# A change to a kernel

A Trainium2 kernel in raw Bass. Each change is traced through the code before it is run; then its result is given, and at the end why.

## The inputs

From the reference program:

~~~python
kernel_name = 'mk_prb_d1_jaxref_r4_e9b5a7'
_drawn_inputs = setup_inputs
def setup_inputs(seed: int=0):
    np.random.seed(seed)
    _w = jnp.asarray
    def _L0_attn_setup():
        import jax, jax.numpy as jnp
        import numpy as np
        D_MODEL = 256
        N_HEAD = 16
        SEQ = 512
        BATCH = 2
        key = jax.random.key(seed)
        x = jax.random.normal(key, (BATCH, SEQ, D_MODEL), dtype=jnp.float32)
        return {'x': x}
    _L0_attn_in = _L0_attn_setup()
    def _L0_ffn_setup():
        import jax, jax.numpy as jnp
        import numpy as np
        LORA_DIM = 16
        LORA_TOKEN_INDEX = 1
        B, S, D, H = (4, 512, 256, 1024)
        key = jax.random.key(seed)
        ks = jax.random.split(key, 6)
        x = jax.random.normal(ks[0], (B, S, D), dtype=jnp.float32)
        W1 = jax.random.normal(ks[1], (H, D), dtype=jnp.float32) * 0.02
        b1 = jnp.zeros((H,), dtype=jnp.float32)
        W2 = jax.random.normal(ks[2], (D, H), dtype=jnp.float32) * 0.02
        b2 = jnp.zeros((D,), dtype=jnp.float32)
        scale = jnp.asarray(0.001, dtype=jnp.float32)
        return {'x': x, 'W1': W1, 'b1': b1, 'W2': W2, 'b2': b2, 'scale': scale}
    _L0_ffn_in = _L0_ffn_setup()
    _d = {'L0_attn_x': _L0_attn_in['x'], 'L0_ffn_W1': _L0_ffn_in['W1'], 'L0_ffn_b1': _L0_ffn_in['b1'], 'L0_ffn_W2': _L0_ffn_in['W2'], 'L0_ffn_b2': _L0_ffn_in['b2'], 'L0_ffn_scale': _L0_ffn_in['scale']}
    _x0 = _d['L0_attn_x']
    _d['L0_attn_x'] = jax.random.normal(jax.random.fold_in(jax.random.key(seed), 1), (8, 1024, 256), dtype=_x0.dtype)
    del _x0
    return _d
def setup_inputs(seed=0):
    import zlib
    import numpy as np
    out = dict(_drawn_inputs(seed))
    spreads = {'L0_ffn_b1': (0.0, 0.313), 'L0_ffn_b2': (0.0, 0.1)}
    factors = {}
    for name, (base, spread) in spreads.items():
        noise = np.random.default_rng([zlib.crc32(name.encode()), seed]).standard_normal(out[name].shape)
        drawn = base * np.exp(spread * noise) if base else spread * noise
        out[name] = jnp.asarray(drawn.astype(out[name].dtype))
    for name, factor in factors.items():
        out[name] = (out[name] * factor).astype(out[name].dtype)
    return out
~~~

## The kernel

This version passes the check below. Parts that the changes do not touch are left out, as marked.

~~~python
from contextlib import ExitStack
import concourse.bass as bass
from concourse import mybir
FP32 = mybir.dt.float32
FP32R = mybir.dt.float32r
FP16 = mybir.dt.float16
I32 = mybir.dt.int32
ALU = mybir.AluOpType
ACT = mybir.ActivationFunctionType
B, S, D, HID = 8, 1024, 256, 1024
P = 128
HEADS, HD = 16, 16
NT = S // P
DT = D // P
MT = HID // P
BANK = 512
GH = 4
GROUPS = HEADS // GH
VW = 32
QSCALE = 1024.0
EXP_SCALE = HD ** -0.5 / QSCALE ** 2
EPS = 1e-5
CHUNK = 512
TB = CHUNK // P
NLORA = 4
HEAD_ROWS = 4 * HD
SLOTS = [
# ... lines 28 to 37 left out
NS = len(SLOTS)
HALF_DONE = (3, NS - 1)
SEQ = NS * GROUPS
ALL = B * SEQ
RING = 3
assert all(sum(n for _, _, n in segs) == BANK for segs in SLOTS)
assert sum(n for segs in SLOTS for _, _, n in segs) == sum(S - P * kb for kb in range(NT))
def columns(i):
    at = 0
    for kb, q0, n in SLOTS[i]:
        yield kb, q0, n, at, q0 == kb * P
        at += n
DIAG = [sum(c[4] for c in columns(i)) for i in range(NS)]
def masks_before(slot):
    return 2 * (slot // NS * sum(DIAG) + sum(DIAG[:slot % NS]))
PAIRS = SEQ // 2
BETWEEN = {
# ... lines 55 to 57 left out
BEHIND = {
# ... lines 59 to 71 left out
    13: [("ffn2", 1, 0, 18, 24)],
    14: [("ffn2", 1, 1, 0, 6)],
    15: [("ffn2", 1, 1, 6, 12)],
    16: [("ffn2", 1, 1, 12, 18)],
    17: [("ffn2", 1, 1, 18, 24)],
}
FIRST_BETWEEN = {**BETWEEN, 1: [("ffn2", 0, 0, 0, 6)], 2: []}
FIRST_BEHIND = {
    **BEHIND,
    0: [("ffn1", 0, 0, MT)],
    1: [("ffn2", 0, 0, 6, 12)],
    2: [("ffn2", 0, 0, 12, 18)],
    3: [("ffn2", 0, 0, 18, 24)],
    4: [("ffn2", 0, 1, 0, 5)],
    5: [("ffn2", 0, 1, 5, 10)],
    6: [("ffn2", 0, 1, 10, 15)],
    7: [("ffn2", 0, 1, 15, 20)],
    8: [("ffn2", 0, 1, 20, 24)],
}
def bursts(b):
    return (1, 10) if b else (0, 10)
FFN2_PASSES = 3 * MT
LN_STATS, LN_RSTD, LN_APPLY, TURN_XN, SPLIT_PAIR, ADD_B2 = 2, 3, (3, 4), (4, 6), (10, 10), (7, 7)
SCALE_ODD, ADD_M1, SPLIT_XT, SPLIT_M1, ADD_M2, COPY_V, SPLIT_M2 = 9, 9, 11, 13, 15, 16, (17, 0)
PIECES = 4
XT_USES = 4
EARLY = (4, 4)
GELUS = 4
def early_before(b, c):
    return sum(EARLY) * b + sum(EARLY[:c])
def between(b, p):
    return (BETWEEN if b else FIRST_BETWEEN).get(p, ())
def behind(b, p):
    return (BEHIND if b else FIRST_BEHIND).get(p, ())
def heads_of(g):
    return slice(2 * GH * (g // 2) + g % 2, 2 * GH * (g // 2 + 1), 2)
def _uses():
    pieces = []
    for b in range(B):
        for p in range(PAIRS):
            for what, *key in (*between(b, p), *behind(b, p)):
                if what == "ffn1":
                    pieces += [(what, b, key[0], m) for m in range(*key[1:])]
                elif key[3] == FFN2_PASSES:
                    pieces.append((what, b, *key[:2]))
    bank, had, end = {}, [0, 0], {}
    for piece in pieces:
        at = piece[-1] % 2
        bank[piece] = at, had[at]
# ... lines 121 to 123 left out
USE = _uses()
assert len(USE) == B * (2 * MT + 2 * DT)
STACK_DMAS = 2 + GH
STORE_DMAS = 3
QUARTERS = P // VW
OUT_DMAS = QUARTERS * DT * 2
def attention_ffn(nc, x, w1t, w2t, b1, b2, scale, out):
    ctx = ExitStack()
    with ctx:
        def sb(name, shape, dt=FP32):
            return ctx.enter_context(nc.sbuf_tensor(name, shape, dt))
        def pb(name, shape):
            return ctx.enter_context(nc.psum_tensor(name, shape, FP32))
        def sem(name):
            return ctx.enter_context(nc.semaphore(name))
        k_dram = nc.dram_tensor("k_dram", [B, HEADS, HD, 2, S], FP16, kind="Internal").ap()
        q_dram = nc.dram_tensor("q_dram", [B, HEADS, HD, 2, 2, S], FP16, kind="Internal").ap()
        xt_dram = nc.dram_tensor("xt_dram", [B, 2, P, NT // 2, DT, QUARTERS, VW], FP32, kind="Internal").ap()
        even_dram = nc.dram_tensor("even_dram", [B, 2 * NLORA, D], FP32, kind="Internal").ap()
# ... lines 143 to 148 left out
        xt = xt_w2[:, :].rearrange("p (t s) -> p t s", t=DT)
        w2 = xt_w2[:, :].rearrange("p (t o) -> p t o", t=MT)
        w1 = sb("w1", [P, DT, HID])
        xt_hi = sb("xt_hi", [P, DT, S], FP32R)
        xt_lo = sb("xt_lo", [P, DT, S], FP32R)
        xt_pair = sb("xt_pair", [P, 2, DT, S], FP16)
        w1_hi = sb("w1_hi", [P, DT, HID], FP32R)
        w1_lo = sb("w1_lo", [P, DT, HID], FP32R)
        w2_hi = sb("w2_hi", [P, MT, D], FP32R)
        w2_lo = sb("w2_lo", [P, MT, D], FP32R)
# ... lines 159 to 162 left out
        even = sb("even", [P, 2 * NLORA, D])
        odd = sb("odd", [P, DT, 2 * NLORA])
# ... lines 165 to 175 left out
        scale_sb = sb("scale_sb", [P, 1])
        scores = pb("scores", [P, 2, 2 * BANK])
        o_ps = pb("o_ps", [P, 2, BANK])
        work = pb("work", [P, 2, BANK])
        consts_in, b1_in = sem("consts_in"), sem("b1_in")
        ident_zero, ident_made, v_ones_made = sem("ident_zero"), sem("ident_made"), sem("v_ones_made")
        x_in = [sem(f"x_in{i}") for i in range(4)]
        acc_in = [sem("acc_in0"), sem("acc_in1")]
        w1_in, w2_in = sem("w1_in"), sem("w2_in")
        turned, turned_out = sem("turned"), sem("turned_out")
        xt_in = [sem("xt_in0"), sem("xt_in1")]
        stacks_in = [sem("stacks_in0"), sem("stacks_in1")]
        even_out, even_in, out_stored = sem("even_out"), sem("even_in"), sem("out_stored")
        xn_half_ready = sem("xn_half_ready")
        first_t, first_hi, first_lo, first_xt = sem("first_t"), sem("first_hi"), sem("first_lo"), sem("first_xt")
        first_rows, first_even = sem("first_rows"), sem("first_even")
        first_xt_late, first_stacks = sem("first_xt_late"), sem("first_stacks")
        sel_zero, sel_made, spread = sem("sel_zero"), sem("sel_made"), sem("spread")
        pair_out = [sem(f"pair_out{t}") for t in range(DT)]
        scores_ready, exp_done, masked, pv_done = sem("scores_ready"), sem("exp_done"), sem("masked"), sem("pv_done")
        o_evac = [sem("o_evac0"), sem("o_evac1")]
        work_ready = sem("work_ready")
        work_free = [sem("work_free0"), sem("work_free1")]
        g_split, m2_added, gelu_early = sem("g_split"), sem("m2_added"), sem("gelu_early")
        w1_ready, w2_ready = sem("w1_ready"), sem("w2_ready")
        xn_ready, pair_ready, xt_split, v_ready = sem("xn_ready"), sem("pair_ready"), sem("xt_split"), sem("v_ready")
# ... lines 202 to 205 left out
        first_bank = [work[:, 0, :], work[:, 1, :], o_ps[:, 0, :], o_ps[:, 1, :]]
        def x_quarter(eng, b, i):
            blocks = slice(NT // 4 * i, NT // 4 * (i + 1))
            eng.dma_start(xn[:, blocks, :], x[b, :, :].rearrange("(t p) d -> p t d", p=P)[:, blocks, :])\
               .then_inc(x_in[i], 16)
        def acc_quarter(eng, b, j):
            eng.dma_start(acc[VW * j:VW * (j + 1), b % 2, :, :, :],
                          x[b, :, :].rearrange("(a r) (t j c) -> j r t a c", r=VW, t=DT, j=QUARTERS)[j]).then_inc(acc_in[b % 2], 16)
        def out_quarter(eng, b, half, t, j):
            rows = slice(BANK // VW * half, BANK // VW * (half + 1))
            eng.dma_start(out[b, :, :].rearrange("(a r) (t j c) -> j r t a c", r=VW, t=DT, j=QUARTERS)[j, :, t, rows, :],
                          acc[VW * j:VW * (j + 1), b % 2, t, rows, :]).then_inc(out_stored, 16)
        def q_part(eng, b, t, part):
            heads = slice(HEADS // DT * t, HEADS // DT * (t + 1))
            eng.dma_start(q_dram[b, heads, :, :, part, :].rearrange("h c a s -> (h c) a s"),
                          xt_pair[:, part, t, :].unsqueeze(1).broadcast_to([P, 2, S])).then_inc(pair_out[t], 16)
        def stacks_half(eng, b, g, h, tok=slice(0, S)):
            rows = slice(HEAD_ROWS * h, HEAD_ROWS * (h + 1))
            n = tok.stop - tok.start
            eng.dma_start(q_stack[rows, g % 2, :, tok],
                          q_dram[b, heads_of(g), :, :, :, tok].rearrange("(u h) c a e s -> h (c a e) u s", h=2)[h])\
               .then_inc(stacks_in[g % 2], 16)
            for u in range(GH // 2):
                eng.dma_start(k_stack[rows, g % 2, u, tok],
                              k_dram[b, heads_of(g), :, :, tok].rearrange("(u h) c a s -> u h (c a) s", h=2)[u, h]
                              .unsqueeze(1).broadcast_to([2 * HD, 2, n])).then_inc(stacks_in[g % 2], 16)
        @block.sync
        def _(sp):
            def load_x(b):
                for i in range(4):
                    x_quarter(sp, b, i)
            def load_acc(b):
                for j in range(QUARTERS):
                    acc_quarter(sp, b, j)
            def store_acc(b, half, t):
                sp.wait_ge(o_added, 2 * (GROUPS * b + 2 * t + 1) + half + 1)
                sp.wait_ge(ffn_added, 2 * DT * b + DT * half + t + 1)
                for j in range(QUARTERS // 2 if (b, half, t) == (B - 1, 1, 1) else QUARTERS):
                    out_quarter(sp, b, half, t, j)
            def load_w1():
                sp.dma_start(w1[:, :, :], w1t.rearrange("(t p) h -> p t h", p=P)).then_inc(w1_in, 16)
            def load_w2():
                sp.dma_start(w2, w2t.rearrange("(t p) o -> p t o", p=P)).then_inc(w2_in, 16)
            def store_even(b):
                sp.dma_start(even_dram[b, :, :], xn[1:1 + 4 * NLORA:2, 0, :]).then_inc(even_out, 16)
            def load_even(b):
                sp.wait_ge(even_out, 16 * b)
                sp.dma_start(even[:, :, :], even_dram[b, :, :].partition_broadcast(P)).then_inc(even_in, 16)
            def store_k(b, t):
                heads = slice(HEADS // DT * t, HEADS // DT * (t + 1))
                sp.wait_ge(pair_ready, DT * b + t + 1)
                sp.dma_start(k_dram[b, heads, :, :, :].rearrange("h c a s -> (h c) a s"),
                             xt_pair[:, :, t, :]).then_inc(pair_out[t], 16)
            def store_heads(b, t):
                store_k(b, t)
                for part in range(2):
                    q_part(sp, b, t, part)
            def load_stacks(b, g):
                sp.wait_ge(pair_out[g // 2], 16 * STORE_DMAS * (b + 1))
                for h in range(2):
                    stacks_half(sp, b, g, h)
            def store_turned(b, half):
                sp.wait_ge(turned, 2 * (b - 1) + half + 1)
                sp.dma_start(xt_dram[b, half, :, :, :, :, :].rearrange("p n t k r -> p (n t k r)"),
                             xn_turned[:, :, :, :, :].rearrange("p n t k r -> p (n t k r)")).then_inc(turned_out, 16)
            def load_xt(b, half):
                sp.wait_ge(turned_out, 16 * (2 * (b - 1) + half + 1))
                for t in range(DT):
                    for k in range(QUARTERS):
                        sp.dma_start(xt[VW * k:VW * (k + 1), t, BANK * half:BANK * (half + 1)],
                                     xt_dram[b, half, :, :, t, k, :].rearrange("(i c) n r -> c n i r", i=QUARTERS))\
                          .then_inc(xt_in[half], 16)
            def scored(slots):
                sp.wait_ge(scores_ready, 2 * slots)
            x_quarter(sp, 0, 0)
            x_quarter(sp, 0, 2)
            load_w1()
            store_k(0, 0)
            q_part(sp, 0, 0, 0)
            sp.wait_ge(pair_out[0], 16 * STORE_DMAS)
            for h in range(2):
                stacks_half(sp, 0, 0, h, slice(BANK, S))
            sp.wait_ge(xt_split, 1)
            load_w2()
            store_heads(0, 1)
            sp.wait_ge(first_stacks, 2)
            load_stacks(0, 1)
            load_acc(0)
            for b in range(B):
                more = b + 1 < B
                if more:
                    sp.wait_ge(v_ready, GROUPS * (b + 1))
                    if b == 0:
                        sp.wait_ge(first_rows, 2)
                    load_x(b + 1)
                    sp.wait_ge(w1_ready, b + 1)
                    load_w1()
                if b:
                    store_acc(b - 1, 1, 1)
                scored(SEQ * b + NS)
                load_stacks(b, 2)
                if more:
# ... lines 308 to 312 left out
                    store_turned(b + 1, 0)
                    sp.wait_ge(m2_added, b + 1)
                    load_even(b + 1)
                store_acc(b, 0, 0)
                if more:
                    store_turned(b + 1, 1)
                    sp.wait_ge(w2_ready, 2 * b + 2)
                    load_xt(b + 1, 0)
                    load_xt(b + 1, 1)
                scored(SEQ * b + 2 * NS)
                load_stacks(b, 3)
                if more:
                    store_heads(b + 1, 0)
                    store_heads(b + 1, 1)
                    sp.wait_ge(xt_split, b + 2)
                    load_w2()
                    scored(SEQ * b + 3 * NS)
                    load_stacks(b + 1, 0)
                store_acc(b, 1, 0)
                store_acc(b, 0, 1)
                if more:
# ... lines 334 to 338 left out
        def _(pool):
# ... lines 340 to 348 left out
            for k in range(2):
                for u in range(GH // 2):
                    one = ident[:, HEAD_ROWS * u:HEAD_ROWS * (u + 1)].rearrange("p (h g c) -> p h g c", h=2, g=2)[:, :, 0, :]
                    for part in range(2):
                        rows = sel[:, k, u, part, :].rearrange("p (h c a e) -> p h c a e", h=2, c=HD, a=2)
                        rows = rows[:, :, :, :, part] if k else rows[:, :, :, part, :]
                        ins = pool.tensor_copy(rows, one.unsqueeze(3).broadcast_to([P, 2, HD, 2]))
            ins.then_inc(sel_made, 1)
            pool.wait_ge(xn_ready, 1)
            for g in range(GROUPS):
# ... lines 359 to 372 left out
        def _(act):
            def exps(slot):
                for half in range(2):
                    act.wait_ge(scores_ready, 2 * slot + half + 1)
                    act.activation(probs[:, slot % RING, 2 * half:2 * half + 2, :].rearrange("p h q -> p (h q)"),
                                   scores[:, half, :], ACT.Exp, scale=EXP_SCALE).then_inc(exp_done, 1)
            def copy_even(half):
                act.wait_ge(first_rows, half + 1)
                act.copy(even[:, NLORA * half:NLORA * (half + 1), :].rearrange("p i d -> p (i d)"),
                         work[:, :, :].rearrange("p a n -> p (a n)"))\
                   .then_inc(first_even, 1)
            def gelus(b, c):
                for m in range(MT):
                    bank, had, end = USE["ffn1", b, c, m]
                    done = MT * (2 * b + c) + m
                    if m < EARLY[c]:
                        act.wait_ge(work_free[bank], had + 1)
                        act.activation(gelu[:, m % GELUS, :], gelu[:, m % GELUS, :], ACT.Gelu,
                                       bias=b1_sb[:, m:m + 1]).then_inc(gelu_early, 1)
                        continue
                    act.wait_ge(work_ready, end + 1)
                    act.wait_ge(g_split, done + 1 - GELUS)
                    act.activation(gelu[:, m % GELUS, :], work[:, bank, :], ACT.Gelu,
                                   bias=b1_sb[:, m:m + 1]).then_inc(work_free[bank], 1)
            x_quarter(act, 0, 1)
            x_quarter(act, 0, 3)
            act.dma_start(scale_sb[:, :], scale.partition_broadcast(P)).then_inc(consts_in, 16)
            act.dma_start(b1_sb[:, :], b1).then_inc(b1_in, 16)
            for j in range(QUARTERS):
                act.dma_start(b2_sb[VW * j:VW * (j + 1), :, :],
                              b2.rearrange("(t j c) -> j t c", t=DT, j=QUARTERS)[j].partition_broadcast(VW))\
                   .then_inc(consts_in, 16)
            for u in range(XT_USES):
                act.wait_ge(first_t, u + 1)
                act.activation(xt_pair[:, 0, u // 2, BANK * (u % 2):BANK * (u % 2 + 1)], first_bank[u], ACT.Copy,
                               scale=QSCALE).then_inc(first_hi, 1)
            act.wait_ge(pair_ready, 1)
            q_part(act, 0, 0, 1)
            act.wait_ge(spread, 1)
            act.copy(k_stack[:, 0, :, 0:BANK], scores[:, 0, :].rearrange("p (u s) -> p u s", u=2)).then_inc(first_stacks, 1)
            for u in range(2):
                act.wait_ge(first_lo, u + 1)
                act.copy(xt[:, 0, BANK * u:BANK * (u + 1)], first_bank[u]).then_inc(first_xt, 1)
            exps(0)
            copy_even(0)
            exps(1)
            copy_even(1)
            act.wait_ge(b1_in, 16)
            for b in range(B):
                for p in range(PAIRS):
                    slot = SEQ * b + 2 * p
                    for ahead in (slot + 2, slot + 3):
                        if ahead < ALL:
                            exps(ahead)
                    if p in bursts(b):
                        gelus(b, bursts(b).index(p))
            act.wait_ge(o_added, 2 * GROUPS * B)
            act.wait_ge(ffn_added, 2 * DT * B)
            for j in range(QUARTERS // 2, QUARTERS):
                out_quarter(act, B - 1, 1, 1, j)
        @block.tensor
        def _(pe):
            def bank_for(*piece):
                bank, had, _ = USE[piece]
                if had:
                    pe.wait_ge(work_free[bank], had)
                return bank
            def scores_of(slot):
                b, g, i = slot // SEQ, slot // NS % GROUPS, slot % NS
                if slot == 0:
                    pe.wait_ge(first_stacks, 2)
                elif slot == 2:
                    pe.wait_ge(stacks_in[0], 16 * STACK_DMAS)
                elif i == 0:
                    pe.wait_ge(stacks_in[g % 2], 16 * STACK_DMAS * (2 * b + g // 2 + 1))
                for half in range(2):
                    if 2 * slot + half >= 2:
                        pe.wait_ge(exp_done, 2 * slot + half - 1)
                    for kb, q0, n, at, _ in columns(i):
                        for h in range(2):
                            rows = slice(HEAD_ROWS * h, HEAD_ROWS * (h + 1))
                            last = pe.matmul(scores[:, half, h * BANK + at:h * BANK + at + n],
                                             k_stack[rows, g % 2, half, kb * P:(kb + 1) * P],
                                             q_stack[rows, g % 2, half, q0:q0 + n], start=at == 0, stop=True,
                                             skip_group_check=True)
                    last.then_inc(scores_ready, 1)
            def times_v(slot):
                b, g, i = slot // SEQ, slot // NS % GROUPS, slot % NS
                if i == 0:
                    pe.wait_ge(v_ready, GROUPS * b + g + 1)
                pe.wait_ge(exp_done, 2 * slot + 2)
                masks = masks_before(slot) + DIAG[i]
                for kb, q0, n, at, diagonal in columns(i):
                    half = q0 // BANK
                    if diagonal:
                        masks += 1
                        pe.wait_ge(masked, masks)
                    if kb == 0 and slot >= NS:
                        pe.wait_ge(o_evac[half], GROUPS * b + g)
                    for j in range(GH):
                        last = pe.matmul(o_ps[VW * j:VW * (j + 1), half, q0 % BANK:q0 % BANK + n],
                                         v_ones[:, kb, heads_of(g).start + 2 * j, :], probs[:, slot % RING, j, at:at + n],
                                         start=kb == 0, stop=True, skip_group_check=True)
                last.then_inc(pv_done, 1)
            def ffn1(b, c, first, until):
                tok = slice(CHUNK * c, CHUNK * (c + 1))
                if c == 0 and first == 0:
                    pe.wait_ge(w1_ready, b + 1)
                    pe.wait_ge(xt_split, b + 1)
                    if b == 0:
                        pe.wait_ge(first_even, 2)
                for m in range(first, until):
                    hid = slice(P * m, P * (m + 1))
                    bank = bank_for("ffn1", b, c, m)
                    passes = [(w, xx, t) for t in range(DT) for w, xx in ((w1_hi, xt_hi), (w1_hi, xt_lo), (w1_lo, xt_hi))]
                    for n, (w, xx, t) in enumerate(passes):
                        last = pe.matmul(work[:, bank, :], w[:, t, hid], xx[:, t, tok],
                                         start=n == 0, stop=n == len(passes) - 1)
                    last.then_inc(work_ready, 1)
            def ffn2(b, c, t, first, until):
                if first == 0 and t == 0:
                    pe.wait_ge(w2_ready, 2 * b + 1)
                bank = bank_for("ffn2", b, c, t) if first == 0 else USE["ffn2", b, c, t][0]
                cols = slice(P * t, P * (t + 1))
                passes = [(gg, w, m) for m in range(MT) for gg, w in ((g_hi, w2_hi), (g_lo, w2_hi), (g_hi, w2_lo))]
                for n in range(first, until):
                    gg, w, m = passes[n]
                    if t == 0 and n % 3 == 0:
                        pe.wait_ge(g_split, MT * (2 * b + c) + m + 1)
                    if t == 0 and n == FFN2_PASSES // 2:
                        pe.wait_ge(w2_ready, 2 * b + 2)
                    last = pe.matmul(work[:, bank, :], w[:, m, cols], gg[:, m, :],
                                     start=n == 0, stop=n == FFN2_PASSES - 1)
                    if (c, t, n) == (1, 1, FFN2_PASSES // 2 - 1):
                        last.then_inc(w2_half_free, 1)
                if until == FFN2_PASSES:
                    last.then_inc(work_ready, 1)
            pe.wait_ge(ident_made, 1)
            for u in range(XT_USES):
                pe.wait_ge(xn_half_ready if u == 0 else xn_ready, 1)
                for t in range(BANK // P):
                    last = pe.transpose(first_bank[u][:, P * t:P * (t + 1)],
                                        xn[:, 4 * (u % 2) + t, P * (u // 2):P * (u // 2 + 1)], ident)
                last.then_inc(first_t, 1)
            pe.wait_ge(sel_made, 1)
            pe.wait_ge(first_lo, 1)
            for k in range(2):
                for u in range(GH // 2):
# ... lines 521 to 523 left out
                last.then_inc(spread, 1)
            def spread_even(half):
                for i in range(NLORA):
                    row = 2 * (NLORA * half + i) + 1
                    last = pe.matmul(work[:, i // 2, D * (i % 2):D * (i % 2 + 1)],
                                     ident[:, row:row + 1].broadcast_to([P, P]), xn[:, 0, :], start=i % 2 == 0, stop=True,
                                     skip_group_check=True)
                last.then_inc(first_rows, 1)
            scores_of(0)
            pe.wait_ge(first_xt, 2)
            spread_even(0)
            scores_of(1)
            pe.wait_ge(first_even, 1)
            spread_even(1)
            for b in range(B):
                for p in range(PAIRS):
                    slot = SEQ * b + 2 * p
                    if slot + 2 < ALL:
                        scores_of(slot + 2)
                    end = (b, p) == (B - 1, PAIRS - 1)
                    if slot == 0:
                        pe.wait_ge(first_xt_late, 2)
                    if not end:
                        times_v(slot)
                        times_v(slot + 1)
                    for what, *arg in between(b, p):
                        ffn2(b, *arg)
                    if slot + 3 < ALL:
# ... lines 552 to 561 left out
        def _(dve):
            links = [0]
            def link(ins):
                links[0] += 1
                ins.then_inc(chain, 1)
                dve.wait_ge(chain, links[0])
            def ln_stats(b):
                for t in range(NT):
                    if t % (NT // 4) == 0:
                        dve.wait_ge(x_in[t // (NT // 4)], 16 * b + 16)
                    ins = dve.bn_stats(stats[:, t, :], xn[:, t, :])
                link(ins)
                for t in range(NT):
                    ins = dve.bn_aggr(mean_var[:, t, :], stats[:, t, :])
                link(ins)
            def ln_rstd():
                link(dve.tensor_scalar(var_eps[:, :, :], mean_var[:, :, 1:2], EPS, None, ALU.add))
                link(dve.tensor_scalar(newton[:, :, :].bitcast(I32), var_eps[:, :, :].bitcast(I32), 1, None,
                                       ALU.logical_shift_right))
                link(dve.tensor_scalar(rstd[:, :, :].bitcast(I32), newton[:, :, :].bitcast(I32), -1.0,
                                       float(0x5F3759DF), ALU.mult, ALU.add))
                for _ in range(3):
                    link(dve.scalar_tensor_tensor(newton[:, :, :], rstd[:, :, :], -0.5, rstd[:, :, :], ALU.mult, ALU.mult))
                    link(dve.tensor_tensor(newton[:, :, :], newton[:, :, :], var_eps[:, :, :], ALU.mult))
                    link(dve.scalar_tensor_tensor(rstd[:, :, :], newton[:, :, :], 1.5, rstd[:, :, :], ALU.add, ALU.mult))
            def ln_apply(half, done):
                for t in range(NT // 2 * half, NT // 2 * (half + 1)):
                    ins = dve.tensor_scalar(xn[:, t, :], xn[:, t, :], mean_var[:, t, 0:1], rstd[:, t, :],
                                            ALU.subtract, ALU.mult)
                if done is not None:
                    ins.then_inc(done, 1)
            def evacuated(*piece):
                bank, had, _ = USE[piece]
                dve.wait_ge(work_free[bank], had + 1)
            def turn_xn(half):
                for n in range(2):
                    blocks = slice(2 * n, 2 * n + 2)
                    ins = dve.transpose(xn_turned[:, blocks, :, :, :].rearrange("p n t k r -> p (n t k r)"),
                                        xn[:, NT // 2 * half + 2 * n:NT // 2 * half + 2 * n + 2, :]
                                        .rearrange("p n d -> p (n d)"))
                ins.then_inc(turned, 1)
            def split_pair(b, t):
                for half in range(2):
                    dve.wait_ge(xt_in[half], 16 * DT * QUARTERS * b)
                dve.wait_ge(pair_out[t], 16 * STORE_DMAS * b)
                link(dve.tensor_scalar(xt_pair[:, 0, t, :], xt[:, t, :], QSCALE, None, ALU.mult))
                dve.scalar_tensor_tensor(xt_pair[:, 1, t, :], xt[:, t, :], QSCALE, xt_pair[:, 0, t, :],
                                         ALU.mult, ALU.subtract).then_inc(pair_ready, 1)
            def split(hi, lo, full, done):
                link(dve.tensor_copy(hi, full))
                dve.tensor_tensor(lo, full, hi.bitcast(FP32), ALU.subtract).then_inc(done, 1)
            def scale_odd(b):
                if b:
                    dve.wait_ge(xt_in[0], 16 * DT * QUARTERS * b)
                rows = xt[:, :, 2:2 + 4 * NLORA:2]
                link(dve.tensor_scalar(odd[:, :, :], rows, scale_sb[:, 0:1], None, ALU.mult))
            def split_pieces(hi, lo, full, done, count=PIECES):
                n = hi.shape[1] // count
                pieces = [slice(n * i, n * (i + 1)) for i in range(count)]
                for cols in pieces:
                    ins = dve.tensor_copy(hi[:, cols], full[:, cols])
                link(ins)
                for cols in pieces:
                    ins = dve.tensor_tensor(lo[:, cols], full[:, cols], hi[:, cols].bitcast(FP32), ALU.subtract)
                ins.then_inc(done, 1)
            def split_xt():
                split_pieces(xt_hi[:, :, :].rearrange("p t s -> p (t s)"), xt_lo[:, :, :].rearrange("p t s -> p (t s)"),
                             xt_w2[:, :], xt_split)
            def copy_v(g):
                dve.tensor_copy(v_ones[:, :, heads_of(g), 0:HD],
                                xn[:, :, :].rearrange("p t (h d) -> p t h d", h=HEADS)[:, :, heads_of(g), :])\
                   .then_inc(v_ready, 1)
            def add_m1(b):
                dve.wait_ge(w1_in, 16 * b + 16)
                if b:
                    dve.wait_ge(even_in, 16 * b)
                else:
                    dve.wait_ge(first_even, 1)
                for t in range(DT):
                    for i in range(NLORA):
                        part = w1[:, t, D * i:D * (i + 1)]
                        ins = dve.scalar_tensor_tensor(part, even[:, i, :], odd[:, t, i:i + 1], part, ALU.mult, ALU.add)
                link(ins)
            def split_m1():
                split_pieces(w1_hi[:, :, :].rearrange("p t h -> p (t h)"), w1_lo[:, :, :].rearrange("p t h -> p (t h)"),
                             w1[:, :, :].rearrange("p t h -> p (t h)"), w1_ready)
            def add_m2(b):
                dve.wait_ge(w2_in, 16 * b + 16)
                if b == 0:
                    dve.wait_ge(first_even, 2)
                step = HID // D
                cols = D // NLORA
                w2_v = w2.rearrange("p (c t) o -> p c t o", t=DT)
                for t in range(DT):
                    for i in range(NLORA):
                        part = w2_v[:, :, t, cols * i:cols * (i + 1)]
                        ins = dve.scalar_tensor_tensor(
                            part, even[:, NLORA + i, :].rearrange("p (a c) -> p c a", c=step),
                            odd[:, t, NLORA + i:NLORA + i + 1], part, ALU.mult, ALU.add)
                ins.then_inc(m2_added, 1)
                dve.wait_ge(m2_added, b + 1)
            def split_m2(half):
                rows = slice(MT // 2 * half, MT // 2 * (half + 1))
                split_pieces(w2_hi[:, rows, :].rearrange("p t o -> p (t o)"), w2_lo[:, rows, :].rearrange("p t o -> p (t o)"),
                             w2[:, rows, :].rearrange("p t o -> p (t o)"), w2_ready, PIECES // 2)
            def add_b2(b, t):
                dve.wait_ge(acc_in[b % 2], 16 * QUARTERS * (b // 2 + 1))
                part = acc[:, b % 2, t, :, :]
                link(dve.tensor_tensor(part, part, b2_sb[:, t, :].unsqueeze(1).broadcast_to([P, S // VW, VW]), ALU.add))
            def evac_o(slot):
                b, g, half = slot // SEQ, slot // NS % GROUPS, HALF_DONE.index(slot % NS)
                dve.wait_ge(pv_done, slot + 1)
                dve.transpose(o_sb[:, :], o_ps[:, half, :]).then_inc(o_evac[half], 1)
                dve.wait_ge(o_evac[half], slot // NS + 1)
                o_t = o_sb[:, :].rearrange("p (a c) -> p a c", c=VW)
                link(dve.reciprocal(rden[:, :, :], o_t[:, :, HD:HD + 1]))
                link(dve.tensor_tensor(o_t[:, :, 0:HD], o_t[:, :, 0:HD],
                                       rden[:, :, :].broadcast_to([P, BANK // VW, HD]), ALU.mult))
                part = acc[:, b % 2, g // 2, BANK // VW * half:BANK // VW * (half + 1), HD * (g % 2):HD * (g % 2 + 1)]
                dve.tensor_tensor(part, part, o_t[:, :, 0:HD], ALU.add).then_inc(o_added, 1)
                dve.wait_ge(o_added, 2 * (slot // NS) + half + 1)
            def add_ffn(b, c, t):
                bank, _, end = USE["ffn2", b, c, t]
                dve.wait_ge(work_ready, end + 1)
                dve.transpose(o_sb[:, :], work[:, bank, :]).then_inc(work_free[bank], 1)
                evacuated("ffn2", b, c, t)
                part = acc[:, b % 2, t, CHUNK // VW * c:CHUNK // VW * (c + 1), :]
                dve.tensor_tensor(part, part, o_sb[:, :].rearrange("p (a c) -> p a c", c=VW), ALU.add)\
                   .then_inc(ffn_added, 1)
                dve.wait_ge(ffn_added, 2 * DT * b + DT * c + t + 1)
            def copy_early(b, c, first, until):
                for m in range(first, min(until, EARLY[c])):
                    bank, _, end = USE["ffn1", b, c, m]
                    dve.wait_ge(work_ready, end + 1)
                    dve.tensor_copy(gelu[:, m % GELUS, :], work[:, bank, :]).then_inc(work_free[bank], 1)
            def split_gelu(b, c):
                for m in range(MT):
                    if m < EARLY[c]:
                        dve.wait_ge(gelu_early, early_before(b, c) + m + 1)
                    else:
                        evacuated("ffn1", b, c, m)
                    split(g_hi[:, m, :], g_lo[:, m, :], gelu[:, m % GELUS, :], g_split)
            dve.wait_ge(v_ones_made, 1)
# ... lines 705 to 708 left out
            for u in range(XT_USES):
                tok = slice(BANK * (u % 2), BANK * (u % 2 + 1))
                dve.wait_ge(first_hi, u + 1)
                ins = dve.scalar_tensor_tensor(xt_pair[:, 1, u // 2, tok], first_bank[u], QSCALE,
                                               xt_pair[:, 0, u // 2, tok], ALU.mult, ALU.subtract)
                ins.then_inc(first_lo, 1)
                if u % 2:
                    dve.wait_ge(first_lo, u + 1)
                    dve.sem_inc(pair_ready, 1)
            dve.wait_ge(consts_in, 16 * (1 + QUARTERS))
            dve.wait_ge(spread, 2)
            dve.tensor_copy(q_stack[:, 0, :, 0:BANK], scores[:, 1, :].rearrange("p (u s) -> p u s", u=2))\
               .then_inc(first_stacks, 1)
            for u in range(2):
                dve.tensor_copy(xt[:, 1, BANK * u:BANK * (u + 1)], first_bank[2 + u]).then_inc(first_xt_late, 1)
            dve.wait_ge(first_xt_late, 2)
            dve.wait_ge(first_xt, 2)
            scale_odd(0)
            split_xt()
            add_m1(0)
            split_m1()
            for b in range(B):
                more = b + 1 < B
                for p in range(PAIRS):
                    slot = SEQ * b + 2 * p
                    end = (b, p) == (B - 1, PAIRS - 1)
                    def evac_slots():
                        for s in (slot, slot + 1):
                            if s % NS in HALF_DONE:
                                evac_o(s)
                    if p == SPLIT_M2[0] and more:
                        dve.wait_ge(w2_half_free, b + 1)
                        split_m2(0)
                    if b == 0 and p == 0:
                        add_m2(0)
                        split_m2(0)
                    if b == 0 and p == 1:
                        for t in range(DT):
                            add_b2(0, t)
                    if p not in bursts(b) and not end:
                        evac_slots()
                    if p == SPLIT_M2[1] and b:
                        split_m2(1)
                    for what, *arg in behind(b, p):
                        if what == "ffn1":
                            copy_early(b, *arg)
                            if arg[2] == MT:
                                split_gelu(b, arg[0])
                        elif arg[3] == FFN2_PASSES:
                            add_ffn(b, *arg[:2])
                    if b == 0 and p == bursts(b)[0]:
                        split_m2(1)
                    if p in bursts(b) or end:
                        evac_slots()
                    if more:
                        if p == LN_STATS:
                            ln_stats(b + 1)
                        if p == LN_RSTD:
# ... lines 767 to 798 left out
def kernel(**inputs):
# ... lines 800 to 811 left out
    args = [nc.dram_tensor(n, a.shape, mybir.dt.from_np(a.dtype), kind="ExternalInput").ap() for n, a in arrays.items()]
    args.append(nc.dram_tensor("out", (B, S, D), FP32, kind="ExternalOutput").ap())
# ... lines 814 to 817 left out
~~~

## The check

Each version is built for the chip and then run in the instruction-level simulator with its race detector on. The run must end, and the outputs must be finite and agree with the reference within bounds. A version can fail by a data race, a semaphore race, a deadlock, NaN or inf, wrong values, a read of memory that it has not written, or a refusal by the build. The simulator fills memory that was never written with NaN and refuses most reads of bytes that still belong to an earlier tile.

## Change 1, to the kernel above

~~~diff
--- before.py
+++ after.py
@@ -75,30 +75,28 @@
     16: [("ffn2", 1, 1, 12, 18)],
     17: [("ffn2", 1, 1, 18, 24)],
 }
+FIRST_AHEAD = [("ffn1", 0, 0, 1)]
 FIRST_BETWEEN = {**BETWEEN, 1: [("ffn2", 0, 0, 0, 6)], 2: []}
 FIRST_BEHIND = {
     **BEHIND,
-    0: [("ffn1", 0, 0, MT)],
+    0: [("ffn1", 0, 1, MT)],
     1: [("ffn2", 0, 0, 6, 12)],
-    2: [("ffn2", 0, 0, 12, 18)],
-    3: [("ffn2", 0, 0, 18, 24)],
-    4: [("ffn2", 0, 1, 0, 5)],
-    5: [("ffn2", 0, 1, 5, 10)],
-    6: [("ffn2", 0, 1, 10, 15)],
-    7: [("ffn2", 0, 1, 15, 20)],
-    8: [("ffn2", 0, 1, 20, 24)],
+    2: [],
 }
 def bursts(b):
     return (1, 10) if b else (0, 10)
 FFN2_PASSES = 3 * MT
 LN_STATS, LN_RSTD, LN_APPLY, TURN_XN, SPLIT_PAIR, ADD_B2 = 2, 3, (3, 4), (4, 6), (10, 10), (7, 7)
 SCALE_ODD, ADD_M1, SPLIT_XT, SPLIT_M1, ADD_M2, COPY_V, SPLIT_M2 = 9, 9, 11, 13, 15, 16, (17, 0)
+FIRST_B2 = 4
 PIECES = 4
 XT_USES = 4
 EARLY = (4, 4)
 GELUS = 4
 def early_before(b, c):
     return sum(EARLY) * b + sum(EARLY[:c])
+def ahead(b, p):
+    return FIRST_AHEAD if (b, p) == (0, 0) else ()
 def between(b, p):
     return (BETWEEN if b else FIRST_BETWEEN).get(p, ())
 def behind(b, p):
@@ -109,7 +107,7 @@
     pieces = []
     for b in range(B):
         for p in range(PAIRS):
-            for what, *key in (*between(b, p), *behind(b, p)):
+            for what, *key in (*ahead(b, p), *between(b, p), *behind(b, p)):
                 if what == "ffn1":
                     pieces += [(what, b, key[0], m) for m in range(*key[1:])]
                 elif key[3] == FFN2_PASSES:
@@ -187,9 +185,11 @@
         stacks_in = [sem("stacks_in0"), sem("stacks_in1")]
         even_out, even_in, out_stored = sem("even_out"), sem("even_in"), sem("out_stored")
         xn_half_ready = sem("xn_half_ready")
-        first_t, first_hi, first_lo, first_xt = sem("first_t"), sem("first_hi"), sem("first_lo"), sem("first_xt")
+        first_t, first_hi, first_lo = sem("first_t"), sem("first_hi"), sem("first_lo")
+        first_xt_hi, first_xt_lo = sem("first_xt_hi"), sem("first_xt_lo")
+        first_w1 = sem("first_w1")
         first_rows, first_even = sem("first_rows"), sem("first_even")
-        first_xt_late, first_stacks = sem("first_xt_late"), sem("first_stacks")
+        first_stacks = sem("first_stacks")
         sel_zero, sel_made, spread = sem("sel_zero"), sem("sel_made"), sem("spread")
         pair_out = [sem(f"pair_out{t}") for t in range(DT)]
         scores_ready, exp_done, masked, pv_done = sem("scores_ready"), sem("exp_done"), sem("masked"), sem("pv_done")
@@ -280,13 +280,12 @@
             x_quarter(sp, 0, 0)
             x_quarter(sp, 0, 2)
             load_w1()
+            load_w2()
             store_k(0, 0)
             q_part(sp, 0, 0, 0)
             sp.wait_ge(pair_out[0], 16 * STORE_DMAS)
             for h in range(2):
                 stacks_half(sp, 0, 0, h, slice(BANK, S))
-            sp.wait_ge(xt_split, 1)
-            load_w2()
             store_heads(0, 1)
             sp.wait_ge(first_stacks, 2)
             load_stacks(0, 1)
@@ -298,7 +297,10 @@
                     if b == 0:
                         sp.wait_ge(first_rows, 2)
                     load_x(b + 1)
-                    sp.wait_ge(w1_ready, b + 1)
+                    if b:
+                        sp.wait_ge(w1_ready, b)
+                    else:
+                        sp.wait_ge(first_w1, NLORA)
                     load_w1()
                 if b:
                     store_acc(b - 1, 1, 1)
@@ -324,7 +326,7 @@
                 if more:
                     store_heads(b + 1, 0)
                     store_heads(b + 1, 1)
-                    sp.wait_ge(xt_split, b + 2)
+                    sp.wait_ge(xt_split, b + 1)
                     load_w2()
                     scored(SEQ * b + 3 * NS)
                     load_stacks(b + 1, 0)
@@ -408,15 +410,18 @@
                                scale=QSCALE).then_inc(first_hi, 1)
             act.wait_ge(pair_ready, 1)
             q_part(act, 0, 0, 1)
+            def high_xt(u):
+                act.copy(xt_hi[:, u // 2, BANK * (u % 2):BANK * (u % 2 + 1)], first_bank[u]).then_inc(first_xt_hi, 1)
+            for u in range(2):
+                high_xt(u)
             act.wait_ge(spread, 1)
             act.copy(k_stack[:, 0, :, 0:BANK], scores[:, 0, :].rearrange("p (u s) -> p u s", u=2)).then_inc(first_stacks, 1)
-            for u in range(2):
-                act.wait_ge(first_lo, u + 1)
-                act.copy(xt[:, 0, BANK * u:BANK * (u + 1)], first_bank[u]).then_inc(first_xt, 1)
+            for u in range(2, XT_USES):
+                high_xt(u)
+            copy_even(0)
             exps(0)
-            copy_even(0)
+            copy_even(1)
             exps(1)
-            copy_even(1)
             act.wait_ge(b1_in, 16)
             for b in range(B):
                 for p in range(PAIRS):
@@ -477,11 +482,15 @@
             def ffn1(b, c, first, until):
                 tok = slice(CHUNK * c, CHUNK * (c + 1))
                 if c == 0 and first == 0:
-                    pe.wait_ge(w1_ready, b + 1)
-                    pe.wait_ge(xt_split, b + 1)
-                    if b == 0:
+                    if b:
+                        pe.wait_ge(w1_ready, b)
+                        pe.wait_ge(xt_split, b)
+                    else:
+                        pe.wait_ge(first_xt_lo, 3)
                         pe.wait_ge(first_even, 2)
                 for m in range(first, until):
+                    if b == 0 and c == 0 and m % 2 == 0:
+                        pe.wait_ge(first_w1, m // 2 + 1)
                     hid = slice(P * m, P * (m + 1))
                     bank = bank_for("ffn1", b, c, m)
                     passes = [(w, xx, t) for t in range(DT) for w, xx in ((w1_hi, xt_hi), (w1_hi, xt_lo), (w1_lo, xt_hi))]
@@ -529,20 +538,22 @@
                                      ident[:, row:row + 1].broadcast_to([P, P]), xn[:, 0, :], start=i % 2 == 0, stop=True,
                                      skip_group_check=True)
                 last.then_inc(first_rows, 1)
+            pe.wait_ge(first_xt_lo, 2)
+            spread_even(0)
             scores_of(0)
-            pe.wait_ge(first_xt, 2)
-            spread_even(0)
-            scores_of(1)
             pe.wait_ge(first_even, 1)
             spread_even(1)
+            scores_of(1)
             for b in range(B):
                 for p in range(PAIRS):
                     slot = SEQ * b + 2 * p
+                    for _, *arg in ahead(b, p):
+                        ffn1(b, *arg)
                     if slot + 2 < ALL:
                         scores_of(slot + 2)
                     end = (b, p) == (B - 1, PAIRS - 1)
                     if slot == 0:
-                        pe.wait_ge(first_xt_late, 2)
+                        pe.wait_ge(first_xt_lo, XT_USES)
                     if not end:
                         times_v(slot)
                         times_v(slot + 1)
@@ -611,8 +622,7 @@
                 link(dve.tensor_copy(hi, full))
                 dve.tensor_tensor(lo, full, hi.bitcast(FP32), ALU.subtract).then_inc(done, 1)
             def scale_odd(b):
-                if b:
-                    dve.wait_ge(xt_in[0], 16 * DT * QUARTERS * b)
+                dve.wait_ge(xt_in[0], 16 * DT * QUARTERS * b)
                 rows = xt[:, :, 2:2 + 4 * NLORA:2]
                 link(dve.tensor_scalar(odd[:, :, :], rows, scale_sb[:, 0:1], None, ALU.mult))
             def split_pieces(hi, lo, full, done, count=PIECES):
@@ -633,10 +643,7 @@
                    .then_inc(v_ready, 1)
             def add_m1(b):
                 dve.wait_ge(w1_in, 16 * b + 16)
-                if b:
-                    dve.wait_ge(even_in, 16 * b)
-                else:
-                    dve.wait_ge(first_even, 1)
+                dve.wait_ge(even_in, 16 * b)
                 for t in range(DT):
                     for i in range(NLORA):
                         part = w1[:, t, D * i:D * (i + 1)]
@@ -645,7 +652,7 @@
             def split_m1():
                 split_pieces(w1_hi[:, :, :].rearrange("p t h -> p (t h)"), w1_lo[:, :, :].rearrange("p t h -> p (t h)"),
                              w1[:, :, :].rearrange("p t h -> p (t h)"), w1_ready)
-            def add_m2(b):
+            def add_m2(b, rows=slice(0, HID // D)):
                 dve.wait_ge(w2_in, 16 * b + 16)
                 if b == 0:
                     dve.wait_ge(first_even, 2)
@@ -654,12 +661,15 @@
                 w2_v = w2.rearrange("p (c t) o -> p c t o", t=DT)
                 for t in range(DT):
                     for i in range(NLORA):
-                        part = w2_v[:, :, t, cols * i:cols * (i + 1)]
+                        part = w2_v[:, rows, t, cols * i:cols * (i + 1)]
                         ins = dve.scalar_tensor_tensor(
-                            part, even[:, NLORA + i, :].rearrange("p (a c) -> p c a", c=step),
+                            part, even[:, NLORA + i, :].rearrange("p (a c) -> p c a", c=step)[:, rows, :],
                             odd[:, t, NLORA + i:NLORA + i + 1], part, ALU.mult, ALU.add)
-                ins.then_inc(m2_added, 1)
-                dve.wait_ge(m2_added, b + 1)
+                if rows.stop < step:
+                    link(ins)
+                else:
+                    ins.then_inc(m2_added, 1)
+                    dve.wait_ge(m2_added, b + 1)
             def split_m2(half):
                 rows = slice(MT // 2 * half, MT // 2 * (half + 1))
                 split_pieces(w2_hi[:, rows, :].rearrange("p t o -> p (t o)"), w2_lo[:, rows, :].rearrange("p t o -> p (t o)"),
@@ -694,8 +704,8 @@
                     bank, _, end = USE["ffn1", b, c, m]
                     dve.wait_ge(work_ready, end + 1)
                     dve.tensor_copy(gelu[:, m % GELUS, :], work[:, bank, :]).then_inc(work_free[bank], 1)
-            def split_gelu(b, c):
-                for m in range(MT):
+            def split_gelu(b, c, first=0, until=MT):
+                for m in range(first, until):
                     if m < EARLY[c]:
                         dve.wait_ge(gelu_early, early_before(b, c) + m + 1)
                     else:
@@ -716,17 +726,49 @@
                     dve.wait_ge(first_lo, u + 1)
                     dve.sem_inc(pair_ready, 1)
             dve.wait_ge(consts_in, 16 * (1 + QUARTERS))
+            for t in range(DT):
+                ins = dve.tensor_scalar(odd[:, t, :], first_bank[2 * t][:, 2:2 + 4 * NLORA:2], scale_sb[:, 0:1], None, ALU.mult)
+            link(ins)
+            def low_xt(u):
+                tok = slice(BANK * (u % 2), BANK * (u % 2 + 1))
+                dve.wait_ge(first_xt_hi, u + 1)
+                dve.tensor_tensor(xt_lo[:, u // 2, tok], first_bank[u], xt_hi[:, u // 2, tok].bitcast(FP32), ALU.subtract)\
+                   .then_inc(first_xt_lo, 1)
+            for u in range(2):
+                low_xt(u)
             dve.wait_ge(spread, 2)
             dve.tensor_copy(q_stack[:, 0, :, 0:BANK], scores[:, 1, :].rearrange("p (u s) -> p u s", u=2))\
                .then_inc(first_stacks, 1)
-            for u in range(2):
-                dve.tensor_copy(xt[:, 1, BANK * u:BANK * (u + 1)], first_bank[2 + u]).then_inc(first_xt_late, 1)
-            dve.wait_ge(first_xt_late, 2)
-            dve.wait_ge(first_xt, 2)
-            scale_odd(0)
-            split_xt()
-            add_m1(0)
-            split_m1()
+            for u in range(2, XT_USES):
+                low_xt(u)
+            def first_w1_quarter(i):
+                cols = slice(D * i, D * (i + 1))
+                for t in range(DT):
+                    ins = dve.scalar_tensor_tensor(w1[:, t, cols], even[:, i, :], odd[:, t, i:i + 1], w1[:, t, cols],
+                                                   ALU.mult, ALU.add)
+                link(ins)
+                split(w1_hi[:, :, cols], w1_lo[:, :, cols], w1[:, :, cols], first_w1)
+            def first_burst():
+                half = MT // 2
+                low, high = (xx[:, 0:half, :].rearrange("p t o -> p (t o)") for xx in (w2_lo, w2_hi))
+                full = w2[:, 0:half, :].rearrange("p t o -> p (t o)")
+                add_m2(0, slice(0, 2))
+                copy_early(0, 0, 1, 2)
+                link(dve.tensor_copy(high, full))
+                for m in range(2, EARLY[0]):
+                    copy_early(0, 0, m, m + 1)
+                split_gelu(0, 0, 0, half)
+                dve.tensor_tensor(low, full, high.bitcast(FP32), ALU.subtract).then_inc(w2_ready, 1)
+                split_gelu(0, 0, half, MT)
+                add_m2(0, slice(2, 4))
+                split_m2(1)
+            dve.wait_ge(w1_in, 16)
+            dve.wait_ge(first_even, 1)
+            for i in range(NLORA - 1):
+                first_w1_quarter(i)
+            copy_early(0, 0, 0, 1)
+            first_w1_quarter(NLORA - 1)
+            first_burst()
             for b in range(B):
                 more = b + 1 < B
                 for p in range(PAIRS):
@@ -739,10 +781,9 @@
                     if p == SPLIT_M2[0] and more:
                         dve.wait_ge(w2_half_free, b + 1)
                         split_m2(0)
-                    if b == 0 and p == 0:
-                        add_m2(0)
-                        split_m2(0)
                     if b == 0 and p == 1:
+                        dve.wait_ge(acc_in[0], 16 * QUARTERS)
+                    if b == 0 and p == FIRST_B2:
                         for t in range(DT):
                             add_b2(0, t)
                     if p not in bursts(b) and not end:
@@ -750,14 +791,12 @@
                     if p == SPLIT_M2[1] and b:
                         split_m2(1)
                     for what, *arg in behind(b, p):
-                        if what == "ffn1":
+                        if what == "ffn1" and (b or p):
                             copy_early(b, *arg)
                             if arg[2] == MT:
                                 split_gelu(b, arg[0])
-                        elif arg[3] == FFN2_PASSES:
+                        elif what == "ffn2" and arg[3] == FFN2_PASSES:
                             add_ffn(b, *arg[:2])
-                    if b == 0 and p == bursts(b)[0]:
-                        split_m2(1)
                     if p in bursts(b) or end:
                         evac_slots()
                     if more:
~~~

### Trace

1. Diff in order.
 - Schedules: `FIRST_AHEAD`; `FIRST_BEHIND` changes keys 0 and 2 and drops overrides 3 to 8; `FIRST_B2`; `_uses` includes `ahead`.
 - Semaphores: `first_xt` and `first_xt_late` go; `first_xt_hi`, `first_xt_lo` and `first_w1` come.
 - SP: `load_w2()` moves up; waits before reloading `w1` and `w2` change.
 - ACT: `high_xt` writes `xt_hi` from PSUM; `copy_even` and `exps` swap.
 - PE: `ffn1` waits change; `spread_even` moves; `ahead` runs at p=0.
 - DVE: `odd` read from PSUM, `low_xt`, `first_w1_quarter`, `first_burst`, `add_m2` by rows, `add_b2` at p=4.

2. Pieces and work banks. At (0,0) `_uses` walks ffn1 m=0, then m=1..7. PE runs `ffn1(0,0,0,1)` before its scores and times_v, then m=1..7 from behind; the PE lines for behind are left out. m=0 takes bank 0 with `had`=0, m=1 bank 1 with 0, m=2 bank 0 with 1. BEHIND keys 3 to 8 are left out. Printed keys 13 to 17 follow the burst at 10, so 4 to 8 would follow the burst at 1 likewise, and `assert len(USE) == B * (2 * MT + 2 * DT)` counts whole pieces.

3. First transposes. `first_bank[u]` holds d-block u//2 and token half u%2. `high_xt(u)` writes `xt_hi[:, u // 2, BANK * (u % 2):...]`, and `low_xt(u)` waits `first_xt_hi >= u+1` and subtracts the same slice. Operands are one PSUM and one SBUF tensor on DVE, legal. `odd[:, t, :]` reads `first_bank[2*t][:, 2:18:2]`: eight tokens 2,4..16 of block t, as `scale_odd` took from `xt`. `scale_sb` is covered by `consts_in >= 80`, and `link(ins)` lands `odd` before use.

4. Can ACT and DVE meet in one bank? ACT passes `pair_ready >= 1`, so DVE's residuals for u=0,1 are done, and reads work bank 0 in `high_xt(0)`. DVE reads u=2,3 in `o_ps`, then bank 0 for `odd`. No wait orders these two bank-0 reads; `high_xt(2)` against the t=1 read is likewise unordered. The Trainium skill's PSUM page says even read against read collides on one bank and quadrant. Neither changes bytes, so it is no ordinary data conflict; only a detector that counts reads against reads would report it. This remains a residual risk.

5. Overwriting the transposes. PE waits `first_xt_lo >= 2` before `spread_even(0)` writes both work banks. `low_xt(1)` follows the `odd` read on DVE, past its linked wait, and follows both ACT reads through `first_xt_hi`. `times_v(0)` overwrites `o_ps` after `first_xt_lo >= 4`. Both covered.

6. Startup order, as a possible cycle. PE: spread_even(0), scores_of(0), `first_even >= 1`, spread_even(1), scores_of(1). ACT: high_xt 0,1, `spread >= 1`, k_stack copy, high_xt 2,3, copy_even(0), exps(0), copy_even(1), exps(1). scores_of(0) needs `first_stacks >= 2`, given by ACT's copy and DVE's copy after low_xt(1). scores_of(1) needs exp_done 1 and 2, from exps(0). copy_even(1) needs first_rows 2, issued before scores_of(1). No engine waits on something behind itself.

7. `w1`. DVE waits `w1_in >= 16` and `first_even >= 1`; quarter i uses columns 256i..256i+255 and even row i. Its update is linked, then `split` links hi and increments `first_w1`. PE m=0 waits 1, m=2 waits 2, m=6 waits 4; m=1 sits in quarter 0. m=0 also needs token half 0 for both d-blocks, u=0 and u=2: `first_xt_lo >= 3`. `first_even >= 2` releases the work banks from copy_even(1). Token half 1 has the earlier wait for 4. The SP reload of `w1` waits `first_w1 >= 4`.

8. Shifted counts. split_m1 and split_xt now first run for b=1, giving 1. `ffn1(1)` waits 1 on each, `ffn1(7)` waits 7. SP at b=0 waits `xt_split >= 1` before loading the next `w2`; at b=1 `load_w1` waits `w1_ready >= 1`. Each names the right batch.

9. Shared `xt`/`w2` bytes: does the early `load_w2()` trample a batch-0 `xt`? The diff removes the ACT and DVE copies into `xt`, scale_odd(0) and the first split_xt, so none exists. `load_xt(1)` waits `w2_ready >= 2`, after both batch-0 halves.

10. `w2`. c has four values and m=2c+t, so rows 0:2 cover m=0..3, exactly `half=4`. Even's view sliced to [P,2,64] matches the part. stop 2 < 4 links; the second call has stop 4 and makes the single `m2_added` increment to 1. The hi copy is linked before `low`. `w2_ready` becomes 1, then 2 through `split_m2(1)`. The deleted loop calls are thus replaced once each.

11. The burst by hand. DVE copies m=0 to gelu 0, work_free[0]=1, then finishes quarter 3. m=1 gives work_free[1]=1. PE m=2 and m=3 proceed; copies of m=2,3 free m=4,5. ACT, past exps(2) and exps(3), does early gelus 0..3; m=4 waits `g_split >= 1`, which split_gelu m=0 supplies. Its work_free[0]=3 frees PE m=6 and feeds DVE's m=4. m=7 waits g_split 4 likewise. The burst needs no DVE evacuation: the first demand for `o_evac` is slot 9, while evac_o(3) runs at p=1. In the loop, `(b or p)` skips the repeat.

12. `acc`. evac_o(3) at p=1 follows `acc_in[0] >= 64`. b2 is added at p=4; the first store needs o_added 3, slot 12 at p=6, so no store precedes it. Addition order alters only rounding.

13. Forecast: counts, shapes and lifetimes balance on the printed lines. The riskiest new access is PE's overwrite of work banks that both `odd` and `high_xt` read, closed by `pe.wait_ge(first_xt_lo, 2)`. The unordered bank-0 reads of step 4 are the main doubt, ahead of the unseen schedule keys. A pass is expected.

Verdict before the run: it passes the check (chance of passing: 82 in 100).

### Result

The version failed with a data race.

~~~text
PsumBankConflict: PSUM bank conflict (core 0): DVE READ(work) and the earlier Activation READ(work) both use PSUM bank 6, partitions 0-31, and nothing orders them: the earlier instruction is Activation instruction #14 and engine DVE is only synchronized with Activation instructions through #12.
Prior Instruction I-1740 : ACT TensorCopy out=[dt.float32r@xt_hi_set:[[2048, 128], [1, 512]]] in=[dt.float32@work_set:[[1024, 128], [1, 512]]]  update:S[first_xt_hi]++1
Current Instruction I-9532 : DVE TensorScalarPtr wait:S[consts_in]>=80 out=[dt.float32@odd_set:[[16, 128], [1, 8]]] in=[dt.float32@work_set+2:[[1024, 128], [2, 8]], dt.float32@scale_sb_set:[[1, 128], [1, 1]]] op0=AluOpType.mult reverse0=False op1=AluOpType.bypass reverse1=False apply_transpose=False is_tensor_scalar_addr=False is_scalar_tensor_tensor=False is_tensor_tensor_scan=False negate_second_output=False 
~~~

## Trying a fix

Step 4 names the fault: DVE's t=0 `odd` read, I-9532, meets `high_xt(0)`, Activation #14, in bank 6, while DVE is synchronized only through #12. Order both `odd` reads after `first_xt_hi`; likewise order `high_xt(2)` and `high_xt(3)` after DVE's residual reads through `first_lo`.

~~~diff
--- before.py
+++ after.py
@@ -412,4 +412,5 @@
             q_part(act, 0, 0, 1)
             def high_xt(u):
+                act.wait_ge(first_lo, u + 1)
                 act.copy(xt_hi[:, u // 2, BANK * (u % 2):BANK * (u % 2 + 1)], first_bank[u]).then_inc(first_xt_hi, 1)
             for u in range(2):
@@ -727,10 +728,9 @@
                     dve.sem_inc(pair_ready, 1)
             dve.wait_ge(consts_in, 16 * (1 + QUARTERS))
-            for t in range(DT):
-                ins = dve.tensor_scalar(odd[:, t, :], first_bank[2 * t][:, 2:2 + 4 * NLORA:2], scale_sb[:, 0:1], None, ALU.mult)
-            link(ins)
             def low_xt(u):
                 tok = slice(BANK * (u % 2), BANK * (u % 2 + 1))
                 dve.wait_ge(first_xt_hi, u + 1)
+                if u % 2 == 0:
+                    link(dve.tensor_scalar(odd[:, u // 2, :], first_bank[u][:, 2:2 + 4 * NLORA:2], scale_sb[:, 0:1], None, ALU.mult))
                 dve.tensor_tensor(xt_lo[:, u // 2, tok], first_bank[u], xt_hi[:, u // 2, tok].bitcast(FP32), ALU.subtract)\
                    .then_inc(first_xt_lo, 1)
~~~

Each `odd` read now follows ACT's read of its bank and precedes `low_xt(1)` or `low_xt(3)`, whose counts release `work` and `o_ps` to PE. The `first_lo` waits depend only on earlier ACT work, so they close no cycle. The chain has one more link, counted by `links`. The remaining risk is a later conflict hidden by this one, or a left-out schedule key; a pass is likelier than not. Chance of passing: 79 in 100.

The patched version passed the check.

The patched version was not run on a chip. The patch cures the fault, and `odd` is still read from PSUM. For u=0,1 the new ACT wait repeats `pair_ready`; for u=2,3 no run tested it alone. The forecast's "depend only on earlier ACT work" is false: DVE makes those increments, also behind `dve.wait_ge(v_ones_made, 1)` and DVE lines that are left out. That reason alone therefore excludes no cycle; the run shows that none closed.

## Why change 1 failed

The Trainium skill's PSUM page decides it: ScalarE and VectorE must not use one bank × quadrant at once, reads included. A chip would be harmed when the reads overlap: the page measures `PSUM_COLLISION` and wrong data in the reads.

The earlier kernel took `odd` from SBUF through `scale_odd(0)`. Its late ACT copies of u=0,1 waited `first_lo`, and DVE itself copied u=2,3.

The trace in hindsight. Step 4 found the exact pair, "No wait orders these two bank-0 reads", then played it down: "Neither changes bytes, so it is no ordinary data conflict". It cited the PSUM page's read-against-read rule in the same step and did not apply it. The page also says colliding readers mostly get wrong data, so unchanged bytes are no defence. The step's "only a detector that counts reads against reads would report it" is false: on a chip the overlapping reads raise the error. With no ordering wait, the step should have ended in a forecast of failure.

Step 4 also cleared only the residuals for u=0,1. `act.wait_ge(pair_ready, 1)` says nothing of u=2,3, whose DVE reads of `o_ps` have no printed order against `high_xt(2)` and `high_xt(3)`. The dropped `act.wait_ge(first_lo, u + 1)` guarded only the old copies of u=0,1; the patched version puts it into `high_xt` for all four.

Step 13 is right that `pe.wait_ge(first_xt_lo, 2)` orders PE's overwrite after the reads, but that wait does not order the two readers against each other. It names the unordered reads as the main doubt and still expects a pass, which is its false step.

To carry over. When a change makes two different engines use one PSUM bank in the same 32-partition quadrant, reads included, find the wait or chain of waits that orders the two uses in one direction; a wait that protects a later overwrite does not count.
